# Two-layer network of mixture-of-experts feed-forwards, a Mamba mixture and causal attention

A Trainium2 kernel in raw Bass, and a series of changes to it. Each change is traced through the code, then its result is given.

The kernel keeps 4096 tokens of width 128 in SBUF and runs six stages over them: feed-forward, Mamba mixture, two feed-forwards, attention, feed-forward. Each stage is a series of blocks with one hand-ordered instruction stream per engine, and counters of class `Signal`, which by default start at LEAD = 4, order the engines. In the Mamba stage `mamba_scalars` computes the decay sums, splits them into bf16 slices in `parts`, and the tensor engine turns `parts` into `m.rows`. `mamba_units` then walks 128 units of 128 tokens: `bankL` receives the log decay between token s and token l plus -1e30 for future pairs, the scalar engine takes its exponential into `L`, and the vector engine multiplies that with `bankCB` into `M`. PSUM banks 2 to 7 each have a fixed role, and counts such as `cb`, `XB`, `L` and `M` decide when a bank may be read or rewritten.

## The inputs

The reference program's inputs, by name, type and shape:

~~~text
L0_attn_x: float32 [4, 1024, 128]
L0_attn_router_w: float32 [128, 4]
L0_attn_in_w: float32 [4, 128, 772]
L0_attn_conv_w: float32 [4, 512, 4]
L0_attn_conv_b: float32 [4, 512]
L0_attn_dt_bias: float32 [4, 4]
L0_attn_A_log: float32 [4, 4]
L0_attn_D_skip: float32 [4, 4]
L0_attn_norm_w: float32 [4, 256]
L0_attn_out_w: float32 [4, 256, 128]
L0_ffn_w1s: float32 [128, 512]
L0_ffn_w2s: float32 [128, 512]
L0_ffn_w3s: float32 [512, 128]
L0_ffn_W1: float32 [8, 128, 512]
L0_ffn_W2: float32 [8, 128, 512]
L0_ffn_W3: float32 [8, 512, 128]
L0_ffn_Wg: float32 [128, 8]
L1_attn_w_q: float32 [16, 128]
L1_attn_b_q: float32 [16]
L1_attn_w_k: float32 [16, 128]
L1_attn_b_k: float32 [16]
L1_ffn_W1: float32 [8, 128, 512]
L1_ffn_b1: float32 [8, 512]
L1_ffn_W2: float32 [8, 512, 128]
L1_ffn_b2: float32 [8, 128]
L1_ffn_Wg: float32 [128, 8]
L1_ffn_bg: float32 [8]
~~~

## The kernel

This version passes the check below. Parts that the changes do not touch are left out, as marked.

~~~python
import numpy as np
import concourse.bass as bass
from concourse import mybir
from contextlib import ExitStack
F32 = mybir.dt.float32
BF16 = mybir.dt.bfloat16
I32 = mybir.dt.int32
U32 = mybir.dt.uint32
ALU = mybir.AluOpType
ACT = mybir.ActivationFunctionType
AX = mybir.AxisListType
ds = bass.ds
STAGES = ("ffn0", "mamba", "ffn0", "ffn1", "attn", "ffn1")
P = 128
D = 128
BATCH, SEQ = 4, 1024
TOK = BATCH * SEQ
NT = TOK // P
GRP = 4
NG = NT // GRP
NE = 8
FF = 512
FB = FF // P
EPS = 1e-5
ME, MH = 4, 4
ZW, CW = 256, 512
HD = ZW // MH
MEH = ME * MH
NM = ME + MEH
TAPS = 4
QK = 16
LEAD = 4
class Signal:
    def __init__(self, nc, ctx, name, unit=1, lead=LEAD):
        self.sem = ctx.enter_context(nc.semaphore(name))
        self.unit = unit
        self.base = self.lead = lead * unit
    def at(self, n):
        return n * self.unit + self.base
    def close(self, total):
        self.base += total * self.unit
class Bench:
# ... lines 43 to 45 left out
    def sb(self, name, shape, dt=F32):
        return self.ctx.enter_context(self.nc.sbuf_tensor(name, shape, dt))
    def scope(self, stack):
        self.stages += 1
        tag = self.stages
        return lambda name, shape, dt=F32: stack.enter_context(self.nc.sbuf_tensor(f"{name}_{tag}", shape, dt))
    def counter(self, name, unit=1, lead=LEAD):
        if name not in self.counters:
            self.counters[name] = Signal(self.nc, self.ctx, name, unit, lead)
            self.new.append(self.counters[name])
        return self.counters[name]
    def settle(self, eng):
        eng.sem_inc(self.counters["settled"].sem, 1)
    def start(self):
        if self.new:
            with self.nc.Block() as block:
                @block.sync
                def _(sp):
                    for s in self.new:
                        if s.lead:
                            sp.sem_inc(s.sem, s.lead)
            self.new = []
def bcast(ap, axis, n):
    shape = list(ap.shape)
    return ap.unsqueeze(axis).to_broadcast(shape[:axis] + [n] + shape[axis:])
# ... lines 71 to 120 left out
def normalised(k, back, router, nr, loads, keep_rows):
# ... lines 122 to 135 left out
    with nc.Block() as block:
        @block.vector
        def _(dve):
            V = nc.vector
# ... lines 140 to 163 left out
        def _(pool):
            for g in range(NG):
                r = g % 2
                pool.wait_ge(var_ready.sem, var_ready.at(g + 1))
                pool.wait_ge(xn_ready.sem, xn_ready.at(g - 1))
                nc.gpsimd.tensor_tensor(rstd[:, r, :], mv[:, r, :, 1], k.eps[:, 0:GRP], ALU.add).then_inc(pool_own.sem, 1)
                pool.wait_ge(pool_own.sem, pool_own.at(g + 1))
                nc.gpsimd.tensor_tensor(rstd[:, r, :], rstd[:, r, :], k.minus_half[:, 0:GRP],
                                        ALU.pow).then_inc(rstd_ready.sem, 1)
        @block.sync
        def _(sp):
            bring_back(k, sp, top, back, returned)
            for dst, src in loads:
                sp.dma_start(dst, src, allow_slow_non_contiguous=True).then_inc(weights_in.sem, 16)
            if keep_rows:
                for g in range(NG):
                    sp.wait_ge(xn_ready.sem, xn_ready.at(g + 1))
                    sp.dma_start(rows[:, g * GRP:(g + 1) * GRP, :], xn[:, g * GRP:(g + 1) * GRP, :]).then_inc(stored.sem, 16)
                sp.wait_ge(stored.sem, stored.at(NG))
            sp.wait_ge(weights_in.sem, weights_in.at(len(loads)))
# ... lines 184 to 206 left out
        def _(act):
            def copy(g):
                act.wait_ge(transposed.sem, transposed.at(g + 1))
                nc.scalar.copy(xnT[:, g * GRP * P:(g + 1) * GRP * P], ps_t[:, g % 2, :]).then_inc(xt_copied.sem, 1)
            def keep(g):
                act.wait_ge(routed.sem, routed.at(g + 1))
                nc.scalar.copy(k.logits[:, g * GRP * nr:(g + 1) * GRP * nr], ps_r[:, g % 2, 0:GRP * nr]
                               ).then_inc(logits_kept.sem, 1)
            for g in range(NG + 1):
                if g < NG:
                    copy(g)
                if g and nr:
                    keep(g - 1)
# ... lines 220 to 238 left out
def take_back(k, dve, g, top, back, returned):
    if not top:
        return
    V = k.nc.vector
# ... lines 243 to 266 left out
def route(k, top, slots, alone):
# ... lines 268 to 272 left out
    NB = top * NG
# ... lines 274 to 276 left out
    NP = top * NT
    ps_rank, ps_cnt = k.ps[:, 0, 0:NE * NT], k.ps[:, 1, 0:NE * NT]
    V = nc.vector
# ... lines 280 to 339 left out
        def _(act):
            if top == 2:
                act.wait_ge(weights.sem, weights.at(1))
                nc.scalar.activation(k.small[:, 0:NT], k.small[:, 0:NT], ACT.Exp).then_inc(expd.sem, 1)
        @block.tensor
        def _(pe):
            pe.wait_ge(marks.sem, marks.at(1))
            nc.tensor.matmul(ps_rank, k.before[:, :], k.marks[:, :], start=True, stop=True)
            nc.tensor.matmul(ps_cnt, k.ones_bf[:, :], k.marks[:, :], start=True, stop=True).then_inc(counted.sem, 1)
            if alone:
                open_table(k, slots)
                with pe.Fori(0, NB // 2) as i:
                    for r in range(2):
                        place_tensor(k, pe, i * 2 + r, r, slots)
# ... lines 354 to 361 left out
def place_counters(k):
    k.onehot, k.placed, k.place_own = (k.counter(f"place_{n}") for n in ("onehot_ready", "done", "step"))
# ... lines 364 to 367 left out
def place_vector(k, dve, n, r, slots, top):
    V = k.nc.vector
# ... lines 370 to 399 left out
def place_tensor(k, pe, n, r, slots):
    pe.wait_ge(k.onehot.sem, k.onehot.at(n + 1))
    for j in range(GRP):
        ins = k.nc.tensor.matmul(k.ps[:, 6, 0:2 * slots], k.oh_lane[:, r, j, :], k.oh_slot[:, r, j, 0:2 * slots],
                                 start=False, stop=False, skip_group_check=True)
    ins.then_inc(k.placed.sem, 1)
def shared(k, slots):
# ... lines 407 to 411 left out
    NU = NG * FB
# ... lines 413 to 440 left out
        def _(act):
            with act.Fori(0, NG) as g:
                for b in range(FB):
                    u = g * FB + b
                    act.wait_ge(up.sem, up.at(u + 1))
                    act.wait_ge(ready.sem, ready.at(u - 1))
                    nc.scalar.activation(k.gl[:, b % 2, :], h1[:, b % 2, :], ACT.Gelu).then_inc(acted.sem, 1)
        @block.vector
        def _(dve):
            def inner(g, r):
                dve.wait_ge(down_done.sem, down_done.at(g - 1))
                for b in range(FB):
                    u = g * FB + b
                    dve.wait_ge(acted.sem, acted.at(u + 1))
                    nc.vector.tensor_tensor(k.inner[:, r, b, :], k.gl[:, b % 2, :], h2[:, b % 2, :],
                                            ALU.mult).then_inc(ready.sem, 1)
            def add(g, r):
                dve.wait_ge(down_done.sem, down_done.at(g + 1))
                xg = k.x[:, ds(g * GRP * D, GRP * D)]
                nc.vector.scalar_tensor_tensor(xg, py[:, r, :], 0.5, xg, ALU.mult, ALU.add).then_inc(added.sem, 1)
            def ahead(g, r, i):
                inner(g, r)
                place_vector(k, dve, g, r, slots, 1)
            in_turn(dve, NG, ahead, lambda g, r, i: add(g, r))
            place_end(k, dve, NG, slots, 1)
            dve.wait_ge(added.sem, added.at(NG))
# ... lines 467 to 471 left out
def experts(k, top, slots):
    nc = k.nc
    RING, LAG, AHEAD = 4, 4, 8
# ... lines 475 to 482 left out
    UPS = 2 if top == 1 else RING
# ... lines 484 to 496 left out
    with nc.Block() as block:
# ... lines 498 to 556 left out
        def _(act):
            def weights(s, q, n, e):
                act.wait_ge(up_done.sem, up_done.at(s - 1))
                nc.scalar.copy(k.w_slot[:, q % 2, :], w_up[:, ds(e * wide, wide)]).then_inc(weights_ready.sem, 1)
            def rows(s, q, n):
                act.wait_ge(transposed.sem, transposed.at(s + 1))
                act.wait_ge(up_done.sem, up_done.at(s - 1))
# ... lines 564 to 575 left out
            def step(at, expert):
                if at(0) and top == 2:
                    weights(*at(0), expert(0))
                if at(0):
                    rows(*at(0))
                if at(1) and top == 1:
                    gelu(*at(1))
# ... lines 583 to 587 left out
        def _(dve):
            V = nc.vector
# ... lines 590 to 597 left out
            def bias(s, q, n, e):
                dve.wait_ge(up_done.sem, up_done.at(s + 1))
                V.tensor_tensor(k.hb[:, q, :].rearrange("p (b t) -> p b t", b=FB),
                                h1[:, q, :].rearrange("p (b t) -> p b t", b=FB),
                                bcast(k.b1[:, ds(e * FB, FB)], 2, P), ALU.add).then_inc(biased.sem, 1)
            def silu(s, q, n, e):
                dve.wait_ge(act_done.sem, act_done.at(s + 1))
# ... lines 605 to 647 left out
def attend(k, w):
    nc = k.nc
    QB = SEQ // P
    SCALE = float(QK) ** -0.5
    w_turned, w_ready = k.counter("attn_w_turned"), k.counter("attn_w_ready")
    projected, qk_ready = k.counter("attn_projected"), k.counter("attn_qk_ready")
    q_ready = k.counter("attn_queries_ready")
    scored, masked, maxed, expd, turned, pt_ready, mixed, added = (
        k.counter(f"attn_{n}") for n in ("scored", "masked", "max_ready", "exp_done", "probs_turned",
                                        "probsT_ready", "mixed", "added"))
    own = k.counter("attn_vector_step")
    with ExitStack() as stack:
        S = k.scope(stack)
# ... lines 661 to 664 left out
        probs, pT = S("probs", [P, 2, SEQ]), S("pT", [P, 2, SEQ])
        keep, fill = S("keep", [P, P]), S("fill", [P, P])
        top, nmax, total, inv = (S(n, [P, 2]) for n in ("top", "nmax", "total", "inv"))
        loads = [(wqk[:, 0, :], w["L1_attn_w_q"]), (wqk[:, 1, :], w["L1_attn_w_k"]),
                 (bqk[:, 0:1], w["L1_attn_b_q"].unsqueeze(1)), (bqk[:, 1:2], w["L1_attn_b_k"].unsqueeze(1))]
        prepare(k, None, 0, loads, False)
        ps_s = [k.ps[:, 2 * r:2 * r + 2, :].rearrange("p b n -> p (b n)") for r in range(2)]
        ps_t = k.ps[:, 4:6, :].rearrange("p b n -> p (b n)")
# ... lines 673 to 675 left out
        with nc.Block() as block:
            @block.gpsimd
            def _(pool):
                nc.gpsimd.affine_select(out=keep[:, :], in_=k.ones[:, :], compare_op=ALU.is_ge, fill=0.0, base=0,
                                        pattern=[[-1, P]], channel_multiplier=1).then_inc(w_turned.sem, 1)
                pool.wait_ge(w_turned.sem, w_turned.at(1))
                nc.gpsimd.tensor_scalar(fill[:, :], keep[:, :], -1.0, 10000.0 / SCALE, ALU.add, ALU.mult
                                        ).then_inc(w_turned.sem, 1)
            @block.tensor
            def _(pe):
                for i in range(2):
                    ins = nc.tensor.transpose(ps_t[:, i * QK:(i + 1) * QK], wqk[:, i, :], k.ident[0:QK, 0:QK])
                ins.then_inc(w_ready.sem, 1)
                pe.wait_ge(w_ready.sem, w_ready.at(2))
                with pe.Fori(0, NG) as g:
                    for i in range(2):
                        pe.wait_ge(qk_ready.sem, qk_ready.at(g * 2 + i - 1))
                        k.settle(pe)
                        nc.tensor.matmul(ps_q[0:QK, i, :], wT[:, i, :], k.xnT[:, ds(g * GRP * P, GRP * P)],
                                         start=True, stop=True).then_inc(projected.sem, 1)
            @block.scalar
            def _(act):
                act.wait_ge(w_ready.sem, w_ready.at(1))
                nc.scalar.copy(wT[:, :, :].rearrange("p a n -> p (a n)"), ps_t[:, 0:2 * QK]).then_inc(w_ready.sem, 1)
                with act.Fori(0, NG) as g:
                    for i, dst in enumerate((qT, kT)):
                        act.wait_ge(projected.sem, projected.at(g * 2 + i + 1))
                        nc.scalar.activation(dst[:, ds(g * GRP * P, GRP * P)], ps_q[0:QK, i, :], ACT.Identity,
                                             bias=bqk[:, i:i + 1]).then_inc(qk_ready.sem, 1)
        k.start()
        with nc.Block() as block:
            @block.gpsimd
            def _(pool):
                def queries(b, q):
                    n, r = b * QB + q, q % 2
                    pool.wait_ge(scored.sem, scored.at(n - 1))
                    k.settle(pool)
                    nc.gpsimd.tensor_copy(q_in[:, r, :], qT[:, ds(n * P, P)]).then_inc(q_ready.sem, 1)
                def step(at):
                    if at(1):
                        queries(*at(1))
                weave(pool, BATCH, QB, 1, 2, step)
# ... lines 718 to 751 left out
            def _(act):
                def exponential(b, q):
                    n, r, width = b * QB + q, q % 2, (q + 1) * P
                    act.wait_ge(maxed.sem, maxed.at(n + 1))
                    act.wait_ge(turned.sem, turned.at(n - 1))
                    act.wait_ge(added.sem, added.at(n - 1))
                    nc.scalar.activation(probs[:, r, 0:width], ps_s[r][:, 0:width], ACT.Exp, scale=SCALE,
                                         bias=nmax[:, r:r + 1], accum_out=total[:, r:r + 1]).then_inc(expd.sem, 1)
                def copy(b, q):
                    n, r, width = b * QB + q, q % 2, (q + 1) * P
                    act.wait_ge(turned.sem, turned.at(n + 1))
                    act.wait_ge(mixed.sem, mixed.at(n - 1))
                    nc.scalar.copy(pT[:, r, 0:width], ps_t[:, 0:width]).then_inc(pt_ready.sem, 1)
                def step(at):
                    for stage, d in ((exponential, 0), (copy, -1)):
                        if at(d):
                            stage(*at(d))
                weave(act, BATCH, QB, 1, 2, step)
            @block.vector
            def _(dve):
                V = nc.vector
                def maximum(b, q):
# ... lines 774 to 777 left out
                    dve.wait_ge(own.sem, own.at(n * 3 + 1))
                    V.tensor_tensor(last, last, fill[:, :], ALU.add).then_inc(own.sem, 1)
                    dve.wait_ge(own.sem, own.at(n * 3 + 2))
                    V.tensor_reduce(top[:, r:r + 1], ps_s[r][:, 0:(q + 1) * P], AX.X, ALU.max).then_inc(own.sem, 1)
# ... lines 782 to 784 left out
                def add(b, q):
                    n, r = b * QB + q, q % 2
                    dve.wait_ge(mixed.sem, mixed.at(n + 1))
                    V.reciprocal(inv[:, r:r + 1], total[:, r:r + 1]).then_inc(masked.sem, 1)
                    dve.wait_ge(masked.sem, masked.at(n + 1))
                    xt = k.x[:, ds(n * D, D)]
                    V.scalar_tensor_tensor(xt, ps_o[:, r, :], inv[:, r:r + 1], xt, ALU.mult, ALU.add
# ... lines 792 to 797 left out
        n = BATCH * QB
        for s in (scored, masked, maxed, expd, turned, pt_ready, mixed, added, q_ready):
            s.close(n)
        own.close(3 * n)
# ... lines 802 to 805 left out
def mamba(k, w):
    nc = k.nc
    with ExitStack() as stack:
        S = k.scope(stack)
        m = Weights()
        m.win, m.wout, m.nw = S("win", [P, ME, ZW + CW + MH]), S("wout", [P, ME, 2, D]), S("nw", [P, ME * 2])
        m.cw, m.cb = S("cw", [P, ME * 4, TAPS]), S("cb", [P, ME * 4])
        m.dtb, m.aneg = (S(n, [P, MEH]) for n in ("dtb", "aneg"))
        m.dsk, m.diagD = S("dsk", [P, ME * 2]), S("diagD", [P, ME * 2, P])
        m.tri, m.identb = S("tri", [P, P]), S("identb", [P, P], BF16)
        m.future = S("future", [P, MH, P], BF16)
        m.pickA, m.pickQ = S("pickA", [P, MEH, P], BF16), S("pickQ", [P, ME, MH * P], BF16)
        m.rout = S("rout", [P, NT * ME])
        m.wst, m.ea, m.cd, m.q = (S(n, [P, NT * MEH]) for n in ("wst", "ea", "cd", "q"))
        m.rows = S("rows", [P, NT * P], BF16)
        in_w = w["L0_attn_in_w"]
        loads = [
            (m.win[:, :, :], in_w.rearrange("e d n -> d e n")),
            (m.wout[:, :].rearrange("p e b d -> p (e b) d"), w["L0_attn_out_w"].rearrange("e (b p) d -> p (e b) d", p=P)),
            (m.nw[:, :], w["L0_attn_norm_w"].rearrange("e (b p) -> p (e b)", p=P)),
            (m.cw[:, :, :], w["L0_attn_conv_w"].rearrange("e (b p) k -> p (e b) k", p=P)),
            (m.cb[:, :], w["L0_attn_conv_b"].rearrange("e (b p) -> p (e b)", p=P)),
            (m.dtb[:, :], w["L0_attn_dt_bias"].rearrange("e h -> (e h)").unsqueeze(0).to_broadcast([P, MEH])),
            (m.aneg[:, :], w["L0_attn_A_log"].rearrange("e h -> (e h)").unsqueeze(0).to_broadcast([P, MEH])),
        ]
        by_side = w["L0_attn_D_skip"].rearrange("e (b s) -> s (e b)", s=2)
        for side in range(2):
            loads.append((m.dsk[side * HD:(side + 1) * HD, :], by_side[side].unsqueeze(0).to_broadcast([HD, ME * 2])))
        prepare(k, k.mw[:, :], NM, loads, False)
        with ExitStack() as inner:
            mamba_scalars(k, m, k.scope(inner))
        with ExitStack() as inner:
            mamba_units(k, m, k.scope(inner))
class Weights:
    pass
def mamba_scalars(k, m, S):
    nc = k.nc
    N = NT * MEH
    v, av, u, dt, z0 = (S(n, [P, N]) for n in ("v", "av", "u", "dt", "z0"))
    q = m.q
    mx, sm, parts = S("mx", [P, NT]), S("sm", [P, NT]), S("parts", [P, NT, P], BF16)
    parts_ready, rows_turned, rows_copied = (k.counter(f"scalars_{n}") for n in ("parts_ready", "rows_turned", "rows_copied"))
    consts, own, to_act, acted, a_ready, summed = (
        k.counter(f"scalars_{n}") for n in ("constants", "vector_step", "to_scalar", "scalar_step", "a_ready", "summed"))
    lg = k.logits[:, 0:NT * NM].rearrange("p (t n) -> p t n", n=NM)
    by_head = lambda t: t[:, :].rearrange("p (t n) -> p t n", n=MEH)
    ps_acs, ps_tot = k.ps[:, 0, :], k.ps[:, 1, :]
    k.start()
    with nc.Block() as block:
        @block.gpsimd
        def _(pool):
            G = nc.gpsimd
            do = Chain(pool, consts)
            do(G.affine_select(out=m.tri[:, :], in_=k.ones[:, :], compare_op=ALU.is_ge, fill=0.0, base=0,
                               pattern=[[1, P]], channel_multiplier=-1))
            do(G.tensor_copy(m.identb[:, :], k.ident[:, :]))
            do(G.memset(m.future[:, :, :], 0.0))
            do(G.affine_select(out=m.future[:, :, :], in_=m.future[:, :, :], compare_op=ALU.is_ge, fill=-1e30,
                               base=0, pattern=[[0, MH], [1, P]], channel_multiplier=-1))
            do(G.memset(m.pickA[:, :, :], 0.0))
            do(G.memset(m.pickQ[:, :, :], 0.0))
            for part in range(3):
                do(G.affine_select(out=m.pickA[:, :, :], in_=m.pickA[:, :, :], compare_op=ALU.not_equal, fill=1.0,
                                   base=-MEH * part, pattern=[[-1, MEH], [0, P]], channel_multiplier=1))
                pq = m.pickQ[:, :, :].rearrange("p e (h l) -> p e h l", h=MH)
                do(G.affine_select(out=pq, in_=pq, compare_op=ALU.not_equal, fill=1.0, base=-MEH * (3 + part),
                                   pattern=[[-MH, ME], [-1, MH], [0, P]], channel_multiplier=1))
        @block.vector
        def _(dve):
            V = nc.vector
            do = Chain(dve, own)
            def on_scalar(step):
                dve.sem_inc(to_act.sem, 1)
                dve.wait_ge(acted.sem, acted.at(step))
            rout = m.rout[:, :].rearrange("p (t e) -> p t e", e=ME)
            do(V.memset(parts[:, :, :], 0.0))
            do(V.tensor_reduce(mx[:, :], lg[:, :, 0:ME], AX.X, ALU.max))
            do(V.tensor_tensor(rout, lg[:, :, 0:ME], bcast(mx[:, :], 2, ME), ALU.subtract))
            do(V.tensor_tensor(by_head(v), lg[:, :, ME:NM], bcast(m.dtb[:, :], 1, NT), ALU.add))
            do(V.scalar_tensor_tensor(av[:, :], v[:, :], -1.0, v[:, :], ALU.mult, ALU.max))
            on_scalar(3)
            do(V.tensor_reduce(sm[:, :], rout, AX.X, ALU.add))
            do(V.reciprocal(sm[:, :], sm[:, :]))
            do(V.tensor_tensor(rout, rout, bcast(sm[:, :], 2, ME), ALU.mult))
            do(V.tensor_scalar(av[:, :], u[:, :], 1.0, None, ALU.add))
            on_scalar(4)
# ... lines 892 to 899 left out
            do(V.tensor_scalar(u[:, :], dt[:, :], 1e-19, None, ALU.max))
            V.scalar_tensor_tensor(by_head(v), by_head(dt), -1.0, bcast(m.aneg[:, :], 1, NT), ALU.mult, ALU.mult
                                   ).then_inc(a_ready.sem, 1)
            on_scalar(5)
# ... lines 904 to 909 left out
            for t in (m.ea, m.cd):
                first = t[:, :].rearrange("p (b c n) -> p b c n", b=BATCH, n=MEH)[:, :, 0, :]
                do(V.memset(first, 0.0))
            for src, first in ((acs, 0), (q, 3)):
                for part in range(3):
                    out = parts[:, :, (first + part) * MEH:(first + part + 1) * MEH]
                    do(V.tensor_copy(out, by_head(src)))
                    if part < 2:
                        do(V.tensor_tensor(by_head(src), by_head(src), out, ALU.subtract))
            dve.sem_inc(parts_ready.sem, 1)
            do(V.tensor_scalar(m.cw[:, :, :], m.cw[:, :, :], 0.5, None, ALU.mult))
            do(V.tensor_scalar(m.cb[:, :], m.cb[:, :], 0.5, None, ALU.mult))
            do(V.tensor_scalar(m.rout[:, :], m.rout[:, :], 0.5, None, ALU.mult))
            for e in range(ME):
                for b in range(2):
                    do(V.tensor_scalar(m.wout[:, e, b, :], m.wout[:, e, b, :], m.nw[:, e * 2 + b:e * 2 + b + 1],
                                       None, ALU.mult))
            for n in range(ME * 2):
                do(V.tensor_scalar(m.diagD[:, n, :], k.ident[:, :], m.dsk[:, n:n + 1], None, ALU.mult))
            k.scalar_steps = do.n
            dve.wait_ge(consts.sem, consts.at(12))
        @block.scalar
        def _(act):
            do = Chain(act, acted)
            act.wait_ge(to_act.sem, to_act.at(1))
            do(nc.scalar.activation(m.rout[:, :], m.rout[:, :], ACT.Exp))
            do(nc.scalar.activation(u[:, :], av[:, :], ACT.Exp, scale=-1.0))
            do(nc.scalar.activation(m.aneg[:, :], m.aneg[:, :], ACT.Exp))
            act.wait_ge(to_act.sem, to_act.at(2))
            do(nc.scalar.activation(dt[:, :], av[:, :], ACT.Ln))
            act.wait_ge(to_act.sem, to_act.at(3))
            do(nc.scalar.activation(q[:, :], u[:, :], ACT.Ln))
            act.wait_ge(to_act.sem, to_act.at(4))
            do(nc.scalar.activation(m.wst[:, :], av[:, :], ACT.Exp))
            do(nc.scalar.activation(m.ea[:, :], dt[:, :], ACT.Exp))
            do(nc.scalar.activation(m.cd[:, :], ps_tot, ACT.Exp))
            with act.Fori(0, NG // 2) as i:
                for r in range(2):
                    g = i * 2 + r
                    act.wait_ge(rows_turned.sem, rows_turned.at(g + 1))
                    nc.scalar.copy(m.rows[:, ds(g * GRP * P, GRP * P)], k.ps[:, 2 + r, :]).then_inc(rows_copied.sem, 1)
            act.wait_ge(rows_copied.sem, rows_copied.at(NG))
        @block.tensor
        def _(pe):
            pe.wait_ge(consts.sem, consts.at(1))
            pe.wait_ge(a_ready.sem, a_ready.at(1))
            nc.tensor.matmul(ps_acs, m.tri[:, :], v[:, :], start=True, stop=True)
            nc.tensor.matmul(ps_tot, k.ones[:, :], v[:, :], start=True, stop=True).then_inc(summed.sem, 1)
            pe.wait_ge(consts.sem, consts.at(2))
            pe.wait_ge(parts_ready.sem, parts_ready.at(1))
            with pe.Fori(0, NG // 2) as i:
                for r in range(2):
                    g = i * 2 + r
                    pe.wait_ge(rows_copied.sem, rows_copied.at(g - 1))
                    k.settle(pe)
                    for j in range(GRP):
                        ins = nc.tensor.matmul(k.ps[:, 2 + r, j * P:(j + 1) * P],
                                               parts[:, ds(g * GRP + j, 1), :].rearrange("p a n -> p (a n)"),
                                               m.identb[:, :], start=True, stop=True)
                    ins.then_inc(rows_turned.sem, 1)
    parts_ready.close(1)
    rows_turned.close(NG)
    rows_copied.close(NG)
    own.close(k.scalar_steps)
    consts.close(12)
    to_act.close(4)
    acted.close(8)
    a_ready.close(1)
    summed.close(1)
def mamba_units(k, m, S):
    nc = k.nc
    NJ = SEQ // P
    NP = BATCH * ME
    NU, NB = NP * NJ, CW // P
    NQ = NU // GRP
    OPEN, ZLEAD, CLOSE = 1, 4, 6
    PIECE = 13
    cv, th = S("cv", [P, 2, SEQ]), S("th", [P, SEQ])
    xbc, sz = S("xbc", [P, 2, NB, SEQ]), S("sz", [P, 8, ZW])
    state, carried = S("state", [P, ME, ZW]), S("carried", [P, 2, ZW])
    XB, L, M, Xw = S("XB", [P, 2, ZW + P]), S("L", [P, 2, MH * P]), S("M", [P, 2, MH * P]), S("Xw", [P, 2, ZW])
    t1, t2, y2, yT, sq = S("t1", [P, ZW]), S("t2", [P, 2, ZW]), S("y2", [P, 8, ZW]), S("yT", [P, 2, ZW]), S("sq", [P, ZW])
    ss, rs, gain = S("ss", [P, 2, GRP]), S("rs", [P, 2, GRP]), S("gain", [P, 2, GRP])
    names = ("proj", "started", "conv", "tanh", "sigmoid", "silu")
    a = {n: k.counter(f"piece_{n}") for n in names}
    names = ("z", "z_tanh", "z_gate", "x_turned", "cb", "exponent", "XB", "L", "M", "Xw", "y", "s", "carried", "state",
             "t2", "y2", "squared", "yT_turned", "yT", "out", "added")
    b = {n: k.counter(f"unit_{n}") for n in names}
    tap_done, t1_done, gain_ready = k.counter("piece_tap"), k.counter("unit_t1"), k.counter("batch_gain")
    gown, init = k.counter("batch_gain_step"), k.counter("group_init")
    piece = k.ps[:, 0:2, :].rearrange("p b n -> p (b n)")
    bankZ, bankX, bankL, bankY, bankS, bankYT = (k.ps[:, i, :] for i in range(2, 8))
    bankCB, bankO = bankX[:, 3 * P:4 * P], bankYT[:, ZW:ZW + D]
    heads = lambda t: t.rearrange("p (h d) -> p h d", h=MH)
    third = k.xn[:, :, :].rearrange("p (b j) d -> p b (j d)", b=NB)
    def channels(pas, blk):
        return third[:, blk, :] if pas % 3 == 2 else xbc[:, pas % 3, blk, :]
    def inc(ins, sig):
        ins.then_inc(sig.sem, 1)
    def wait(eng, sig, n):
        if n > 0:
            eng.wait_ge(sig.sem, sig.at(n))
    def unit(u):
        pas, j = divmod(u, NJ)
        seq, e = divmod(pas, ME)
        return pas, e, j, seq * NJ + j
    def piece_of(t, lag):
        first = t - lag + PIECE
        n = first // 2
        return n if first % 2 == 0 and 0 <= n < NP * NB else None
# ... lines 1020 to 1022 left out
    with nc.Block() as block:
        @block.tensor
        def _(pe):
# ... lines 1026 to 1035 left out
            def z_unit(u):
                _, e, _, tile = unit(u)
                wait(pe, b["z_gate"], u)
                inc(nc.tensor.matmul(bankZ[:, 0:ZW], k.xnT[:, tile * P:(tile + 1) * P], m.win[:, e, 0:ZW],
                                     start=True, stop=True), b["z"])
            def open_unit(u):
                pas, e, j, tile = unit(u)
                cols = slice(j * P, (j + 1) * P)
                if j == 0:
                    wait(pe, a["silu"], pas * NB + 4)
                wait(pe, b["XB"], u)
                wait(pe, b["M"], u)
                inc(nc.tensor.matmul(bankCB, channels(pas, 2)[:, cols], channels(pas, 3)[:, cols], start=True, stop=True),
                    b["cb"])
                for blk in range(3):
                    ins = nc.tensor.transpose(bankX[:, blk * P:(blk + 1) * P], channels(pas, blk)[:, cols], k.ident[:, :])
                inc(ins, b["x_turned"])
                wait(pe, b["L"], u)
                rows = m.rows[:, tile * P:(tile + 1) * P]
                nc.tensor.matmul(bankL, m.identb[:, :], m.future[:, :, :].rearrange("p h l -> p (h l)"),
                                 start=True, stop=False, skip_group_check=True)
                nc.tensor.matmul(bankL, rows, m.pickQ[:, e, :], start=False, stop=False, skip_group_check=True)
                for h in range(MH):
                    ins = nc.tensor.matmul(bankL[:, h * P:(h + 1) * P], m.pickA[:, e * MH + h, :], rows,
                                           start=False, stop=(h == MH - 1), skip_group_check=True)
                inc(ins, b["exponent"])
            def mix_unit(u):
                pas, e, j, _ = unit(u)
                r, cols = u % 2, slice(j * P, (j + 1) * P)
                wait(pe, b["XB"], u + 1)
                wait(pe, b["Xw"], u + 1)
                wait(pe, b["state"], u)
                inc(nc.tensor.matmul(bankS[:, 0:ZW], XB[:, r, ZW:ZW + P], Xw[:, r, :], start=True, stop=True), b["s"])
                wait(pe, b["t2"], u)
                nc.tensor.matmul(bankY[:, ZW:2 * ZW], channels(pas, 3)[:, cols], state[:, e, :], start=True, stop=True)
                for h in range(MH):
                    hd = slice(h * HD, (h + 1) * HD)
                    if h % 2 == 0:
                        blk = h // 2
                        nc.tensor.matmul(bankY[:, blk * P:(blk + 1) * P], channels(pas, blk)[:, cols],
                                         m.diagD[:, e * 2 + blk, :], start=True, stop=False, skip_group_check=True)
                    if h == 0:
                        wait(pe, b["M"], u + 1)
                    ins = nc.tensor.matmul(bankY[:, hd], M[:, r, h * P:(h + 1) * P], XB[:, r, hd], start=False, stop=True,
                                           skip_group_check=True)
                inc(ins, b["y"])
            def turn_unit(u):
# ... lines 1083 to 1096 left out
            for t in steps:
                if ok(t + ZLEAD):
                    z_unit(t + ZLEAD)
                if ok(t + OPEN):
                    open_unit(t + OPEN)
                if ok(t - CLOSE):
                    turn_unit(t - CLOSE)
# ... lines 1104 to 1110 left out
        def _(act):
            A = nc.scalar
            def begin(n):
# ... lines 1114 to 1117 left out
                inc(A.activation(cv[:, n % 2, :], piece[:, :], ACT.Identity, scale=m.cw[:, c, TAPS - 1:TAPS],
                                 bias=m.cb[:, c:c + 1]), a["started"])
            def tanh_piece(n):
                wait(act, a["conv"], n + 1)
                wait(act, a["silu"], n)
                inc(A.activation(th[:, :], cv[:, n % 2, :], ACT.Tanh), a["tanh"])
            def z_unit(u):
                wait(act, b["z"], u + 1)
                wait(act, b["y2"], u - 7)
                inc(A.activation(sz[:, u % 8, :], bankZ[:, 0:ZW], ACT.Tanh, scale=0.5), b["z_tanh"])
            def open_unit(u):
                r = u % 2
                wait(act, b["x_turned"], u + 1)
                wait(act, b["y"], u - 1)
                inc(A.copy(XB[:, r, :], bankX[:, 0:ZW + P]), b["XB"])
                wait(act, b["exponent"], u + 1)
                wait(act, b["M"], u - 1)
                inc(A.activation(L[:, r, :], bankL, ACT.Exp), b["L"])
            def square(u):
                wait(act, b["y2"], u + 1)
# ... lines 1138 to 1146 left out
            for t in steps:
                if piece_of(t, 1) is not None:
                    begin(piece_of(t, 1))
                if ok(t + ZLEAD):
                    z_unit(t + ZLEAD)
                if ok(t + OPEN):
                    open_unit(t + OPEN)
                if ok(t - CLOSE):
                    close_unit(t - CLOSE)
# ... lines 1156 to 1160 left out
        def _(dve):
            V = nc.vector
# ... lines 1163 to 1171 left out
                inc(V.scalar_tensor_tensor(out, piece[:, 0:SEQ - back], m.cw[:, c, i:i + 1], out, ALU.mult, ALU.add),
                    tap_done if i < 2 else a["conv"])
            def twice_sigmoid(n):
                wait(dve, a["tanh"], n + 1)
                inc(V.tensor_scalar(th[:, :], th[:, :], 1.0, None, ALU.add), a["sigmoid"])
            def gate(u):
                wait(dve, b["z_tanh"], u + 1)
                inc(V.scalar_tensor_tensor(sz[:, u % 8, :], sz[:, u % 8, :], 1.0, bankZ[:, 0:ZW], ALU.add, ALU.mult),
                    b["z_gate"])
            def matrices(u):
                r = u % 2
                wait(dve, b["L"], u + 1)
                wait(dve, b["cb"], u + 1)
                wait(dve, b["y"], u - 1)
                inc(V.tensor_tensor(heads(M[:, r, :]), heads(L[:, r, :]), bcast(bankCB, 1, MH), ALU.mult), b["M"])
            def next_state(u):
                _, e, _, _ = unit(u)
                wait(dve, b["s"], u + 1)
                wait(dve, b["carried"], u + 1)
                wait(dve, b["y"], u + 1)
                inc(V.tensor_tensor(state[:, e, :], bankS[:, 0:ZW], carried[:, u % 2, :], ALU.add), b["state"])
            def decayed(u):
                _, e, _, tile = unit(u)
                c = tile * MEH + e * MH
                wait(dve, b["t2"], u)
                inc(V.tensor_tensor(heads(t1[:, :]), heads(bankY[:, ZW:2 * ZW]), bcast(m.ea[:, c:c + MH], 2, HD), ALU.mult),
                    t1_done)
            def summed(u):
# ... lines 1200 to 1202 left out
            def add(u):
# ... lines 1204 to 1207 left out
                inc(V.scalar_tensor_tensor(xt, bankO, gain[:, u // GRP % 2, u % GRP:u % GRP + 1], xt, ALU.mult, ALU.add), b["added"])
            inc(V.memset(state[:, :, :], 0.0), init)
            wait(dve, init, 1)
            for t in steps:
                if piece_of(t, 2) is not None:
                    tap(piece_of(t, 2), 2)
                if ok(t + ZLEAD):
                    gate(t + ZLEAD)
                if ok(t + OPEN):
                    matrices(t + OPEN)
                if piece_of(t, 1) is not None:
                    tap(piece_of(t, 1), 0)
                if ok(t):
                    next_state(t)
                    decayed(t)
                if ok(t):
                    summed(t)
                if ok(t - CLOSE):
                    add(t - CLOSE)
# ... lines 1227 to 1231 left out
        def _(pool):
            G = nc.gpsimd
# ... lines 1234 to 1238 left out
            def weigh(u):
                _, e, _, tile = unit(u)
                c, r = tile * MEH + e * MH, u % 2
                wait(pool, b["XB"], u + 1)
                wait(pool, b["s"], u - 1)
                inc(G.tensor_tensor(heads(Xw[:, r, :]), heads(XB[:, r, 0:ZW]), bcast(m.wst[:, c:c + MH], 2, HD), ALU.mult),
                    b["Xw"])
            def carry(u):
                _, e, _, tile = unit(u)
                c = tile * MEH + e * MH
                wait(pool, b["state"], u)
                inc(G.tensor_tensor(heads(carried[:, u % 2, :]), heads(state[:, e, :]), bcast(m.cd[:, c:c + MH], 2, HD),
                                    ALU.mult), b["carried"])
            def gated(u):
                wait(pool, b["t2"], u + 1)
                wait(pool, b["z_gate"], u + 1)
                wait(pool, b["yT_turned"], u - 7)
                wait(pool, b["squared"], u - 7)
# ... lines 1257 to 1269 left out
            for t in steps:
                if ok(t):
                    carry(t)
                if ok(t + OPEN):
                    weigh(t + OPEN)
                if ok(t):
                    gated(t)
# ... lines 1277 to 1289 left out
def setup(k, w):
# ... lines 1291 to 1293 left out
    S = k.sb
# ... lines 1295 to 1315 left out
    k.ps = k.ctx.enter_context(nc.psum_tensor("ps", [P, 8, 512], F32))
    k.xn_rows = nc.dram_tensor("xn_rows", [TOK, D], F32, kind="Internal").ap()
    k.y_rows = nc.dram_tensor("y_rows", [2 * TOK + SLOTS2 * P, D], F32, kind="Internal").ap()
# ... lines 1319 to 1327 left out
    with nc.Block() as block:
        @block.sync
        def _(sp):
            for dst, src in copies:
                sp.dma_start(dst, src, allow_slow_non_contiguous=True).then_inc(loads.sem, 16)
            sp.wait_ge(loads.sem, loads.at(len(copies)))
        @block.gpsimd
        def _(pool):
            G = nc.gpsimd
            do = Chain(pool, made)
            do(G.memset(k.ones[:, :], 1.0))
            do(G.affine_select(out=k.ident[:, :], in_=k.ones[:, :], compare_op=ALU.is_equal, fill=0.0, base=0,
                               pattern=[[1, P]], channel_multiplier=-1))
            do(G.affine_select(out=k.before[:, :], in_=k.ones[:, :], compare_op=ALU.is_gt, fill=0.0, base=0,
                               pattern=[[1, P]], channel_multiplier=-1))
            do(G.memset(k.zero[:, :], 0.0))
            do(G.memset(k.minus_half[:, :], -0.5))
            do(G.memset(k.eps[:, :], EPS))
            do(G.iota(k.iota[:, :], pattern=[[1, P]], base=0, channel_multiplier=0, allow_small_or_imprecise_dtypes=True))
            do(G.tensor_copy(k.iota_bf[:, :], k.iota[:, :]))
            for top in (1, 2):
                do(G.iota(k.lane[:, top - 1:top], pattern=[[1, 1]], base=0, channel_multiplier=NT * top,
                          allow_small_or_imprecise_dtypes=True))
                do(G.iota(k.nobody[:, top - 1, :], pattern=[[P, SLOTS2]], base=TOK * top + 1, channel_multiplier=1,
                          allow_small_or_imprecise_dtypes=True))
            do(G.iota(k.tile_of[:, :], pattern=[[1, 2 * NT]], base=1, channel_multiplier=0, allow_small_or_imprecise_dtypes=True))
            do(G.iota(k.falling[:, :], pattern=[[-1, NE]], base=NE, channel_multiplier=0, allow_small_or_imprecise_dtypes=True))
        @block.vector
        def _(dve):
            V = nc.vector
            do = Chain(dve, own)
            do(V.memset(k.ones_bf[:, :], 1.0))
            do(V.memset(k.zeros_bf[:, :], 0.0))
            do(V.memset(k.carry[:, :], 1.0))
            do(V.memset(k.carry[:, :].rearrange("p (e t) -> p e t", e=NE)[:, :, 0:1], 0.0))
# ... lines 1363 to 1372 left out
        def _(dve):
            for g in range(NG):
                take_back(k, dve, g, top, back, returned)
        @block.sync
        def _(sp):
            bring_back(k, sp, top, back, returned)
            for g in range(NG):
                sp.wait_ge(k.added.sem, k.added.at(g + 1))
                sp.dma_start(by_group[:, g], k.x[:, g * GRP * D:(g + 1) * GRP * D].rearrange("p (j d) -> p j d", j=GRP)
                             ).then_inc(out_stored.sem, 16)
            sp.wait_ge(out_stored.sem, out_stored.at(NG))
# ... lines 1384 to 1393 left out
def ffn0(k, w):
    with ExitStack() as stack:
        S = k.scope(stack)
# ... lines 1397 to 1408 left out
        prepare(k, k.wg0[:, :], NE, loads, True)
        route(k, 1, SLOTS1, False)
        shared(k, SLOTS1)
        experts(k, 1, SLOTS1)
def ffn1(k, w):
    nc = k.nc
    done = k.counter("router_biased")
    with ExitStack() as stack:
        S = k.scope(stack)
# ... lines 1418 to 1429 left out
        with nc.Block() as block:
            @block.vector
            def _(dve):
                l3 = k.logits[:, 0:NT * NE].rearrange("p (t e) -> p t e", e=NE)
                nc.vector.tensor_tensor(l3, l3, bcast(k.bg[:, :], 1, NT), ALU.add).then_inc(done.sem, 1)
                for e in range(1, NE, 2):
                    nc.vector.tensor_scalar(k.w2[:, e], k.w2[:, e], 0.5, None, ALU.mult).then_inc(done.sem, 1)
                dve.wait_ge(done.sem, done.at(1 + NE // 2))
# ... lines 1438 to 1440 left out
_INS = ['L0_attn_x', 'L0_attn_router_w', 'L0_attn_in_w', 'L0_attn_conv_w', 'L0_attn_conv_b', 'L0_attn_dt_bias',
# ... lines 1442 to 1444 left out
def kernel(**inputs):
# ... lines 1446 to 1448 left out
    from concourse.bass_utils import run_bass_kernel_spmd as _run
    nc = _bacc.Bacc("TRN2", target_bir_lowering=False, num_devices=1)
    arrays, w = {}, {}
    for name in _INS:
        a = _np.ascontiguousarray(inputs[name])
        arrays[f"in_{name}"] = a
        w[name] = nc.dram_tensor(f"in_{name}", a.shape, _mybir.dt.from_np(a.dtype), kind="ExternalInput").ap()
    out = nc.dram_tensor("out_x", (BATCH, SEQ, D), _mybir.dt.float32, kind="ExternalOutput").ap()
# ... lines 1457 to 1460 left out
~~~

## The check

Each version is built for the chip and then run in the instruction-level simulator with its race detector on. The run must end, and the outputs must be finite and agree with the reference within bounds. A version can fail by a data race (a PSUM bank conflict among them), a semaphore race, a deadlock, NaN or inf, wrong values, a read of memory that it has not written, or a refusal by the build. The simulator fills memory that was never written with NaN and refuses most reads of bytes that still belong to an earlier tile.

## Change 1, to the kernel above

~~~diff
--- before.py
+++ after.py
@@ -813,7 +813,6 @@
         m.dtb, m.aneg = (S(n, [P, MEH]) for n in ("dtb", "aneg"))
         m.dsk, m.diagD = S("dsk", [P, ME * 2]), S("diagD", [P, ME * 2, P])
         m.tri, m.identb = S("tri", [P, P]), S("identb", [P, P], BF16)
-        m.future = S("future", [P, MH, P], BF16)
         m.pickA, m.pickQ = S("pickA", [P, MEH, P], BF16), S("pickQ", [P, ME, MH * P], BF16)
         m.rout = S("rout", [P, NT * ME])
         m.wst, m.ea, m.cd, m.q = (S(n, [P, NT * MEH]) for n in ("wst", "ea", "cd", "q"))
@@ -859,9 +858,6 @@
             do(G.affine_select(out=m.tri[:, :], in_=k.ones[:, :], compare_op=ALU.is_ge, fill=0.0, base=0,
                                pattern=[[1, P]], channel_multiplier=-1))
             do(G.tensor_copy(m.identb[:, :], k.ident[:, :]))
-            do(G.memset(m.future[:, :, :], 0.0))
-            do(G.affine_select(out=m.future[:, :, :], in_=m.future[:, :, :], compare_op=ALU.is_ge, fill=-1e30,
-                               base=0, pattern=[[0, MH], [1, P]], channel_multiplier=-1))
             do(G.memset(m.pickA[:, :, :], 0.0))
             do(G.memset(m.pickQ[:, :, :], 0.0))
             for part in range(3):
@@ -927,7 +923,7 @@
             for n in range(ME * 2):
                 do(V.tensor_scalar(m.diagD[:, n, :], k.ident[:, :], m.dsk[:, n:n + 1], None, ALU.mult))
             k.scalar_steps = do.n
-            dve.wait_ge(consts.sem, consts.at(12))
+            dve.wait_ge(consts.sem, consts.at(10))
         @block.scalar
         def _(act):
             do = Chain(act, acted)
@@ -971,7 +967,7 @@
     rows_turned.close(NG)
     rows_copied.close(NG)
     own.close(k.scalar_steps)
-    consts.close(12)
+    consts.close(10)
     to_act.close(4)
     acted.close(8)
     a_ready.close(1)
@@ -984,15 +980,17 @@
     NQ = NU // GRP
     OPEN, ZLEAD, CLOSE = 1, 4, 6
     PIECE = 13
+    LARGE = 3e38
     cv, th = S("cv", [P, 2, SEQ]), S("th", [P, SEQ])
     xbc, sz = S("xbc", [P, 2, NB, SEQ]), S("sz", [P, 8, ZW])
     state, carried = S("state", [P, ME, ZW]), S("carried", [P, 2, ZW])
     XB, L, M, Xw = S("XB", [P, 2, ZW + P]), S("L", [P, 2, MH * P]), S("M", [P, 2, MH * P]), S("Xw", [P, 2, ZW])
     t1, t2, y2, yT, sq = S("t1", [P, ZW]), S("t2", [P, 2, ZW]), S("y2", [P, 8, ZW]), S("yT", [P, 2, ZW]), S("sq", [P, ZW])
+    past = S("past", [P, P])
     ss, rs, gain = S("ss", [P, 2, GRP]), S("rs", [P, 2, GRP]), S("gain", [P, 2, GRP])
     names = ("proj", "started", "conv", "tanh", "sigmoid", "silu")
     a = {n: k.counter(f"piece_{n}") for n in names}
-    names = ("z", "z_tanh", "z_gate", "x_turned", "cb", "exponent", "XB", "L", "M", "Xw", "y", "s", "carried", "state",
+    names = ("z", "z_tanh", "z_gate", "x_turned", "cb", "exponent", "XB", "masked", "L", "M", "Xw", "y", "s", "carried", "state",
              "t2", "y2", "squared", "yT_turned", "yT", "out", "added")
     b = {n: k.counter(f"unit_{n}") for n in names}
     tap_done, t1_done, gain_ready = k.counter("piece_tap"), k.counter("unit_t1"), k.counter("batch_gain")
@@ -1044,7 +1042,7 @@
                 if j == 0:
                     wait(pe, a["silu"], pas * NB + 4)
                 wait(pe, b["XB"], u)
-                wait(pe, b["M"], u)
+                wait(pe, b["masked"], u)
                 inc(nc.tensor.matmul(bankCB, channels(pas, 2)[:, cols], channels(pas, 3)[:, cols], start=True, stop=True),
                     b["cb"])
                 for blk in range(3):
@@ -1052,9 +1050,7 @@
                 inc(ins, b["x_turned"])
                 wait(pe, b["L"], u)
                 rows = m.rows[:, tile * P:(tile + 1) * P]
-                nc.tensor.matmul(bankL, m.identb[:, :], m.future[:, :, :].rearrange("p h l -> p (h l)"),
-                                 start=True, stop=False, skip_group_check=True)
-                nc.tensor.matmul(bankL, rows, m.pickQ[:, e, :], start=False, stop=False, skip_group_check=True)
+                nc.tensor.matmul(bankL, rows, m.pickQ[:, e, :], start=True, stop=False, skip_group_check=True)
                 for h in range(MH):
                     ins = nc.tensor.matmul(bankL[:, h * P:(h + 1) * P], m.pickA[:, e * MH + h, :], rows,
                                            start=False, stop=(h == MH - 1), skip_group_check=True)
@@ -1178,12 +1174,17 @@
                 wait(dve, b["z_tanh"], u + 1)
                 inc(V.scalar_tensor_tensor(sz[:, u % 8, :], sz[:, u % 8, :], 1.0, bankZ[:, 0:ZW], ALU.add, ALU.mult),
                     b["z_gate"])
+            def mask(u):
+                wait(dve, b["cb"], u + 1)
+                wait(dve, b["M"], u)
+                inc(V.tensor_tensor(past[:, :], bankCB, m.tri[:, :], ALU.mult), b["masked"])
             def matrices(u):
                 r = u % 2
                 wait(dve, b["L"], u + 1)
-                wait(dve, b["cb"], u + 1)
+                wait(dve, b["masked"], u + 1)
                 wait(dve, b["y"], u - 1)
-                inc(V.tensor_tensor(heads(M[:, r, :]), heads(L[:, r, :]), bcast(bankCB, 1, MH), ALU.mult), b["M"])
+                inc(V.scalar_tensor_tensor(heads(M[:, r, :]), heads(L[:, r, :]), LARGE, bcast(past[:, :], 1, MH),
+                                           ALU.min, ALU.mult), b["M"])
             def next_state(u):
                 _, e, _, _ = unit(u)
                 wait(dve, b["s"], u + 1)
@@ -1214,6 +1215,7 @@
                 if ok(t + ZLEAD):
                     gate(t + ZLEAD)
                 if ok(t + OPEN):
+                    mask(t + OPEN)
                     matrices(t + OPEN)
                 if piece_of(t, 1) is not None:
                     tap(piece_of(t, 1), 0)
~~~

The change drops `m.future`, applies the causal mask by multiplying `bankCB` with `m.tri` into `past`, and clamps `L` at `LARGE` before forming `M`. Two things are to be checked: whether `mask` reads `bankCB` only while no other engine accesses the bank of `bankX`, and whether every future entry of `M` is zero and finite without the -1e30 term.

`bankCB` is `bankX[:, 3 * P:4 * P]`, in the same PSUM bank 3 as the transposes into columns 0 to 383. The tensor engine raises `cb` on the first matmul and then issues three transposes into that bank. `mask` waits for `b["cb"]` at `u + 1` and `b["M"]` at `u`; neither covers those transposes or the scalar engine's copy. The Trainium skill's "PSUM — Partial Sum Buffer" calls two engines in one bank and quadrant a collision, so this place is a race.

Entry (s, l) of `bankL` sums `q` at s and `acs` at l, a log decay. For l < s it holds a positive sum over up to 127 tokens, beside the logarithm of `dt` that `ACT.Ln` puts into `q`, and without -1e30 nothing bounds it: about 0.7 per token brings the sum to 88.7, past which fp32 `exp` is inf. `A.activation(L[:, r, :], bankL, ACT.Exp)` writes that inf; `LARGE` acts only later, in `matrices`.

A chip would not be harmed by the inf, since min gives 3e38 and `past` is 0 there, but the check fails on inf. The activation waits on no `masked` of its own unit, so it can overflow before `mask` runs, and the run likely stops at `L`.

Verdict: it produces NaN or inf.

Result: the version produced NaN or inf.

~~~text
NonfiniteError: dt.float32@ps_set+2048:[[4096, 128], [1, 512]]_acted has 2267 nonfinite elements, 3.45916748046875%
~~~

## Change 2, to the kernel above

~~~diff
--- before.py
+++ after.py
@@ -878,7 +878,6 @@
                 dve.sem_inc(to_act.sem, 1)
                 dve.wait_ge(acted.sem, acted.at(step))
             rout = m.rout[:, :].rearrange("p (t e) -> p t e", e=ME)
-            do(V.memset(parts[:, :, :], 0.0))
             do(V.tensor_reduce(mx[:, :], lg[:, :, 0:ME], AX.X, ALU.max))
             do(V.tensor_tensor(rout, lg[:, :, 0:ME], bcast(mx[:, :], 2, ME), ALU.subtract))
             do(V.tensor_tensor(by_head(v), lg[:, :, ME:NM], bcast(m.dtb[:, :], 1, NT), ALU.add))
@@ -927,7 +926,7 @@
             for n in range(ME * 2):
                 do(V.tensor_scalar(m.diagD[:, n, :], k.ident[:, :], m.dsk[:, n:n + 1], None, ALU.mult))
             k.scalar_steps = do.n
-            dve.wait_ge(consts.sem, consts.at(12))
+            dve.wait_ge(consts.sem, consts.at(14))
         @block.scalar
         def _(act):
             do = Chain(act, acted)
~~~

The change removes the vector engine's zeroing of `parts` in `mamba_scalars` and raises its final wait on `consts` from 12 to 14. Two things are to be checked: whether every column of `parts` is written before the tensor engine reads it, and whether the pool engine's chain raises `consts` as far as `consts.at(14)`.

The loop over `((acs, 0), (q, 3))` copies six slices of MEH = 16 columns into `parts`, which are columns 0 to 95. The removed `do(V.memset(parts[:, :, :], 0.0))` was the write for columns 96 to 127. The tensor engine passes `consts.at(2)` and `parts_ready.at(1)`, then takes `parts[:, ds(g * GRP + j, 1), :]`, all 128 columns, as its stationary operand. A quarter of that read lies in bytes that still belong to an earlier tile, and the simulator refuses it. On a chip the stale columns would become rows 96 to 127, where `pickA` and `pickQ` hold zeros, so only a stale inf or NaN pattern would spread.

The pool engine's chain has six steps before `for part in range(3)` and six inside it. `consts` starts at 4 and ends at 16, while `consts.at(14)` is 18, so the vector engine would hang there, on a chip too. That wait stands behind `dve.sem_inc(parts_ready.sem, 1)`, which has already freed the tensor engine, so the read of `parts` is met first.

Verdict: it reads memory that it has not written, or goes out of bounds.

Result: the version read memory that it had not written, or went out of bounds.

~~~text
RuntimeError: Attempt to read data for sbuf tensor parts_4 (id: 92) accessed memory that's potentially conflicting with
  - back_3 (line 51, 
~~~

## Change 3, to the kernel above

~~~diff
--- before.py
+++ after.py
@@ -955,7 +955,7 @@
             pe.wait_ge(a_ready.sem, a_ready.at(1))
             nc.tensor.matmul(ps_acs, m.tri[:, :], v[:, :], start=True, stop=True)
             nc.tensor.matmul(ps_tot, k.ones[:, :], v[:, :], start=True, stop=True).then_inc(summed.sem, 1)
-            pe.wait_ge(consts.sem, consts.at(2))
+            pe.wait_ge(consts.sem, consts.at(7))
             pe.wait_ge(parts_ready.sem, parts_ready.at(1))
             with pe.Fori(0, NG // 2) as i:
                 for r in range(2):
~~~

The change makes the tensor engine wait for `consts.at(7)` instead of `consts.at(2)` before it turns `parts` into rows. Two things are to be checked: whether the pool engine's chain reaches its seventh step without waiting on the tensor engine, and whether `m.identb` is complete before the first matmul that reads it.

`do = Chain(pool, consts)` takes twelve steps: `m.tri` is 1, `m.identb` 2, the pair on `m.future` 3 and 4, the memsets of `m.pickA` and `m.pickQ` 5 and 6, and the first `affine_select` on `m.pickA` 7. Their inputs are `k.ones`, `k.ident` and the chain's own outputs, so no step needs a product of the tensor engine. `consts` starts at 4, `consts.at(7)` is 11, and the chain ends at 16. The matmul that raises `summed` stands in front of the changed line, behind `consts.at(1)`, so the later wait does not hold it back. The wait is released without a circle.

`m.identb` is step 2. The Trainium skill's "GPSIMD Engine Reference" says an instruction completes when all eight cores are done, and that a core starts the next instruction when it has finished its share of the one before, so step 7's completion includes step 2's data. `parts_ready.at(1)` still follows the full memset of `parts` and the six copies. In the loop, g = 0 and 1 wait for `rows_copied` at 3 and 4, which the lead satisfies, and later groups wait for copies that the scalar engine makes from `rows_turned`.

Verdict: it passes the check.

Result: the version passed the check.

## Change 4, on top of change 3

~~~diff
--- before.py
+++ after.py
@@ -841,6 +841,7 @@
 def mamba_scalars(k, m, S):
     nc = k.nc
     N = NT * MEH
+    QUADS = 6 * MEH
     v, av, u, dt, z0 = (S(n, [P, N]) for n in ("v", "av", "u", "dt", "z0"))
     q = m.q
     mx, sm, parts = S("mx", [P, NT]), S("sm", [P, NT]), S("parts", [P, NT, P], BF16)
@@ -859,11 +860,16 @@
             do(G.affine_select(out=m.tri[:, :], in_=k.ones[:, :], compare_op=ALU.is_ge, fill=0.0, base=0,
                                pattern=[[1, P]], channel_multiplier=-1))
             do(G.tensor_copy(m.identb[:, :], k.ident[:, :]))
-            do(G.memset(m.future[:, :, :], 0.0))
-            do(G.affine_select(out=m.future[:, :, :], in_=m.future[:, :, :], compare_op=ALU.is_ge, fill=-1e30,
-                               base=0, pattern=[[0, MH], [1, P]], channel_multiplier=-1))
             do(G.memset(m.pickA[:, :, :], 0.0))
             do(G.memset(m.pickQ[:, :, :], 0.0))
+            do(G.memset(parts[:, :, QUADS:], 1.0))
+            do(G.affine_select(out=parts[:, :, QUADS:], in_=parts[:, :, QUADS:], compare_op=ALU.is_ge, fill=0.0, base=0,
+                               pattern=[[0, NT], [-4, P - QUADS]], channel_multiplier=1))
+            do(G.affine_select(out=parts[:, :, QUADS:], in_=parts[:, :, QUADS:], compare_op=ALU.is_ge, fill=0.0, base=3,
+                               pattern=[[0, NT], [4, P - QUADS]], channel_multiplier=-1))
+            do(G.affine_select(out=m.pickQ[:, :, :].rearrange("p e (h l) -> p (e h) l", h=MH),
+                               in_=m.pickQ[:, :, :].rearrange("p e (h l) -> p (e h) l", h=MH), compare_op=ALU.is_ge,
+                               fill=-1e30, base=4 * QUADS, pattern=[[0, MEH], [1, P]], channel_multiplier=-4))
             for part in range(3):
                 do(G.affine_select(out=m.pickA[:, :, :], in_=m.pickA[:, :, :], compare_op=ALU.not_equal, fill=1.0,
                                    base=-MEH * part, pattern=[[-1, MEH], [0, P]], channel_multiplier=1))
@@ -878,7 +884,6 @@
                 dve.sem_inc(to_act.sem, 1)
                 dve.wait_ge(acted.sem, acted.at(step))
             rout = m.rout[:, :].rearrange("p (t e) -> p t e", e=ME)
-            do(V.memset(parts[:, :, :], 0.0))
             do(V.tensor_reduce(mx[:, :], lg[:, :, 0:ME], AX.X, ALU.max))
             do(V.tensor_tensor(rout, lg[:, :, 0:ME], bcast(mx[:, :], 2, ME), ALU.subtract))
             do(V.tensor_tensor(by_head(v), lg[:, :, ME:NM], bcast(m.dtb[:, :], 1, NT), ALU.add))
@@ -927,7 +932,7 @@
             for n in range(ME * 2):
                 do(V.tensor_scalar(m.diagD[:, n, :], k.ident[:, :], m.dsk[:, n:n + 1], None, ALU.mult))
             k.scalar_steps = do.n
-            dve.wait_ge(consts.sem, consts.at(12))
+            dve.wait_ge(consts.sem, consts.at(14))
         @block.scalar
         def _(act):
             do = Chain(act, acted)
@@ -971,7 +976,7 @@
     rows_turned.close(NG)
     rows_copied.close(NG)
     own.close(k.scalar_steps)
-    consts.close(12)
+    consts.close(14)
     to_act.close(4)
     acted.close(8)
     a_ready.close(1)
@@ -984,15 +989,17 @@
     NQ = NU // GRP
     OPEN, ZLEAD, CLOSE = 1, 4, 6
     PIECE = 13
+    LARGE = 3e38
     cv, th = S("cv", [P, 2, SEQ]), S("th", [P, SEQ])
     xbc, sz = S("xbc", [P, 2, NB, SEQ]), S("sz", [P, 8, ZW])
     state, carried = S("state", [P, ME, ZW]), S("carried", [P, 2, ZW])
     XB, L, M, Xw = S("XB", [P, 2, ZW + P]), S("L", [P, 2, MH * P]), S("M", [P, 2, MH * P]), S("Xw", [P, 2, ZW])
     t1, t2, y2, yT, sq = S("t1", [P, ZW]), S("t2", [P, 2, ZW]), S("y2", [P, 8, ZW]), S("yT", [P, 2, ZW]), S("sq", [P, ZW])
+    past = S("past", [P, P])
     ss, rs, gain = S("ss", [P, 2, GRP]), S("rs", [P, 2, GRP]), S("gain", [P, 2, GRP])
     names = ("proj", "started", "conv", "tanh", "sigmoid", "silu")
     a = {n: k.counter(f"piece_{n}") for n in names}
-    names = ("z", "z_tanh", "z_gate", "x_turned", "cb", "exponent", "XB", "L", "M", "Xw", "y", "s", "carried", "state",
+    names = ("z", "z_tanh", "z_gate", "x_turned", "cb", "exponent", "XB", "masked", "L", "M", "Xw", "y", "s", "carried", "state",
              "t2", "y2", "squared", "yT_turned", "yT", "out", "added")
     b = {n: k.counter(f"unit_{n}") for n in names}
     tap_done, t1_done, gain_ready = k.counter("piece_tap"), k.counter("unit_t1"), k.counter("batch_gain")
@@ -1044,7 +1051,7 @@
                 if j == 0:
                     wait(pe, a["silu"], pas * NB + 4)
                 wait(pe, b["XB"], u)
-                wait(pe, b["M"], u)
+                wait(pe, b["masked"], u)
                 inc(nc.tensor.matmul(bankCB, channels(pas, 2)[:, cols], channels(pas, 3)[:, cols], start=True, stop=True),
                     b["cb"])
                 for blk in range(3):
@@ -1052,9 +1059,7 @@
                 inc(ins, b["x_turned"])
                 wait(pe, b["L"], u)
                 rows = m.rows[:, tile * P:(tile + 1) * P]
-                nc.tensor.matmul(bankL, m.identb[:, :], m.future[:, :, :].rearrange("p h l -> p (h l)"),
-                                 start=True, stop=False, skip_group_check=True)
-                nc.tensor.matmul(bankL, rows, m.pickQ[:, e, :], start=False, stop=False, skip_group_check=True)
+                nc.tensor.matmul(bankL, rows, m.pickQ[:, e, :], start=True, stop=False, skip_group_check=True)
                 for h in range(MH):
                     ins = nc.tensor.matmul(bankL[:, h * P:(h + 1) * P], m.pickA[:, e * MH + h, :], rows,
                                            start=False, stop=(h == MH - 1), skip_group_check=True)
@@ -1178,12 +1183,18 @@
                 wait(dve, b["z_tanh"], u + 1)
                 inc(V.scalar_tensor_tensor(sz[:, u % 8, :], sz[:, u % 8, :], 1.0, bankZ[:, 0:ZW], ALU.add, ALU.mult),
                     b["z_gate"])
+            def mask(u):
+                wait(dve, b["cb"], u + 1)
+                wait(dve, b["XB"], u + 1)
+                wait(dve, b["M"], u)
+                inc(V.tensor_tensor(past[:, :], bankCB, m.tri[:, :], ALU.mult), b["masked"])
             def matrices(u):
                 r = u % 2
                 wait(dve, b["L"], u + 1)
-                wait(dve, b["cb"], u + 1)
+                wait(dve, b["masked"], u + 1)
                 wait(dve, b["y"], u - 1)
-                inc(V.tensor_tensor(heads(M[:, r, :]), heads(L[:, r, :]), bcast(bankCB, 1, MH), ALU.mult), b["M"])
+                inc(V.scalar_tensor_tensor(heads(M[:, r, :]), heads(L[:, r, :]), LARGE, bcast(past[:, :], 1, MH),
+                                           ALU.min, ALU.mult), b["M"])
             def next_state(u):
                 _, e, _, _ = unit(u)
                 wait(dve, b["s"], u + 1)
@@ -1214,6 +1225,7 @@
                 if ok(t + ZLEAD):
                     gate(t + ZLEAD)
                 if ok(t + OPEN):
+                    mask(t + OPEN)
                     matrices(t + OPEN)
                 if piece_of(t, 1) is not None:
                     tap(piece_of(t, 1), 0)
~~~

The change replaces the `m.future` matmul with a four-step staircase held in `parts` and `pickQ`, and finishes the mask through `past` and a clamp at `LARGE`. Two things are to be checked: whether `consts.at(7)` covers every pool write to `parts[:, :, QUADS:]`, and whether staircase, clamp and `m.tri` together leave every future entry of `M` finite and zero.

The chain numbers `m.tri` 1, `m.identb` 2, the memsets of `pickA` and `pickQ` 3 and 4, the steps on `parts[:, :, QUADS:]` 5 to 7, the -1e30 fill 8, and the loop 9 to 14. QUADS is 96, so the pool engine fills columns 96 to 127 and the vector engine's copies fill 0 to 95. `consts.at(7)` covers every pool write to `parts`, the vector engine's wait for `at(14)` covers step 8 before the block ends, and `at(14)` and `close(14)` equal the chain's length.

Steps 6 and 7 leave a 1 at (p, i) for 4i <= p <= 4i + 3. Row 96 + i of `pickQ` is -1e30 where l < 4i, and the later fills of 1.0 touch rows 48 to 95. So every l before s's group of four gets -1e30, and `exp` gives 0. Other future entries span at most three tokens' decay, so `exp` itself stays finite unless the decay nears 30 per token; `LARGE` caps them, and `m.tri`, 1 only for l >= s, makes `past` 0.

`mask` reads bank 3 after `XB` at `u + 1`. That copy follows `x_turned` on the last transpose, and the Trainium skill's "TensorE: Matmul & The Clock Gate" has matmuls complete in program order. The next write waits for `masked`.

Verdict: it passes the check.

Result: the version passed the check.

## Change 5, on top of change 4

~~~diff
--- before.py
+++ after.py
@@ -813,7 +813,6 @@
         m.dtb, m.aneg = (S(n, [P, MEH]) for n in ("dtb", "aneg"))
         m.dsk, m.diagD = S("dsk", [P, ME * 2]), S("diagD", [P, ME * 2, P])
         m.tri, m.identb = S("tri", [P, P]), S("identb", [P, P], BF16)
-        m.future = S("future", [P, MH, P], BF16)
         m.pickA, m.pickQ = S("pickA", [P, MEH, P], BF16), S("pickQ", [P, ME, MH * P], BF16)
         m.rout = S("rout", [P, NT * ME])
         m.wst, m.ea, m.cd, m.q = (S(n, [P, NT * MEH]) for n in ("wst", "ea", "cd", "q"))
@@ -862,14 +861,6 @@
             do(G.tensor_copy(m.identb[:, :], k.ident[:, :]))
             do(G.memset(m.pickA[:, :, :], 0.0))
             do(G.memset(m.pickQ[:, :, :], 0.0))
-            do(G.memset(parts[:, :, QUADS:], 1.0))
-            do(G.affine_select(out=parts[:, :, QUADS:], in_=parts[:, :, QUADS:], compare_op=ALU.is_ge, fill=0.0, base=0,
-                               pattern=[[0, NT], [-4, P - QUADS]], channel_multiplier=1))
-            do(G.affine_select(out=parts[:, :, QUADS:], in_=parts[:, :, QUADS:], compare_op=ALU.is_ge, fill=0.0, base=3,
-                               pattern=[[0, NT], [4, P - QUADS]], channel_multiplier=-1))
-            do(G.affine_select(out=m.pickQ[:, :, :].rearrange("p e (h l) -> p (e h) l", h=MH),
-                               in_=m.pickQ[:, :, :].rearrange("p e (h l) -> p (e h) l", h=MH), compare_op=ALU.is_ge,
-                               fill=-1e30, base=4 * QUADS, pattern=[[0, MEH], [1, P]], channel_multiplier=-4))
             for part in range(3):
                 do(G.affine_select(out=m.pickA[:, :, :], in_=m.pickA[:, :, :], compare_op=ALU.not_equal, fill=1.0,
                                    base=-MEH * part, pattern=[[-1, MEH], [0, P]], channel_multiplier=1))
~~~

The change removes the `m.future` allocation and the four pool steps that build the staircase in `parts[:, :, QUADS:]` and `m.pickQ`. Two things are to be checked: whether all of `parts` is written before the tensor engine reads it, and whether the pool engine's remaining steps raise `consts` to the values in `consts.at(14)` and `consts.close(14)`.

The six `tensor_copy` slices of MEH = 16 fill columns 0 to 95 of `parts`. In the version it starts from, columns 96 to 127 came from `do(G.memset(parts[:, :, QUADS:], 1.0))` and the two `affine_select` steps after it, and these are removed. The tensor engine waits for `consts.at(7)`, which the shortened chain still reaches, and for `parts_ready.at(1)`. It then reads `parts[:, ds(g * GRP + j, 1), :]` over all 128 columns. Of these, 32 lie in bytes that still belong to an earlier tile, and the simulator refuses the read. On a chip the stale rows would meet zeros in `pickA` and `pickQ`, and only an inf or NaN pattern would spread.

The pool engine now has four steps before `for part in range(3)` and six inside it. `consts` goes from 4 to 14, while `consts.at(14)` is 18, so the vector engine's last wait would hang, on a chip too. It stands after `dve.sem_inc(parts_ready.sem, 1)`, so the read of `parts` is met first. `close(14)` only shifts the base for later use, and "mamba" occurs once in `STAGES`.

Verdict: it reads memory that it has not written, or goes out of bounds.

Result: the version read memory that it had not written, or went out of bounds.

~~~text
RuntimeError: Attempt to read data for sbuf tensor parts_4 (id: 91) accessed memory that's potentially conflicting with
  - back_3 (line 51, 
~~~

## Change 6, on top of change 4

~~~diff
--- before.py
+++ after.py
@@ -813,7 +813,6 @@
         m.dtb, m.aneg = (S(n, [P, MEH]) for n in ("dtb", "aneg"))
         m.dsk, m.diagD = S("dsk", [P, ME * 2]), S("diagD", [P, ME * 2, P])
         m.tri, m.identb = S("tri", [P, P]), S("identb", [P, P], BF16)
-        m.future = S("future", [P, MH, P], BF16)
         m.pickA, m.pickQ = S("pickA", [P, MEH, P], BF16), S("pickQ", [P, ME, MH * P], BF16)
         m.rout = S("rout", [P, NT * ME])
         m.wst, m.ea, m.cd, m.q = (S(n, [P, NT * MEH]) for n in ("wst", "ea", "cd", "q"))
@@ -1051,7 +1050,7 @@
                 if j == 0:
                     wait(pe, a["silu"], pas * NB + 4)
                 wait(pe, b["XB"], u)
-                wait(pe, b["masked"], u)
+                wait(pe, b["M"], u)
                 inc(nc.tensor.matmul(bankCB, channels(pas, 2)[:, cols], channels(pas, 3)[:, cols], start=True, stop=True),
                     b["cb"])
                 for blk in range(3):
~~~

The change removes the `m.future` allocation and makes the tensor engine's `open_unit` wait on `M` instead of `masked` before it writes `bankCB`. Two things are to be checked: whether no remaining instruction refers to `m.future`, and whether the count of `M` shows that `mask` has read the previous unit's `bankCB`, without closing a cycle of waits.

The kernel used `m.future` in a memset, in an `affine_select` and in the first matmul into `bankL`. The version it starts from replaced all three with the staircase, so only the allocation was left. Removing it frees MH * P * 2 = 1024 bytes per partition and leaves no use of the name.

`mask(t + OPEN)` and `matrices(t + OPEN)` stand next to each other on the vector engine, and `matrices(u - 1)` waits for `masked` at `u`. `M` at `u` therefore means that `mask(u - 1)` has finished with `bankCB`. `wait(pe, b["XB"], u)` still covers the scalar engine's copy out of bank 3.

Beyond `masked`, `matrices(u - 1)` needs `L` at `u` and `y` at `u - 2`. `L` at `u` comes from `exponent` of unit u - 1, which the tensor engine issued earlier, and `open_unit(u)` itself waits for that count further down. `y` at `u - 2` is already needed by the copy behind `XB` at `u`, through `wait(act, b["y"], u - 1)`. Every added wait rests on work that the tensor engine issues before `open_unit(u)`, so no circle closes.

Verdict: it passes the check.

Result: the version passed the check.
